# A change to a kernel

A Trainium2 kernel in raw Bass. Each change is traced through the code before it is run; then its result is given, and at the end why.

## The inputs

From the reference program:

~~~python
kernel_name = 'mk_xattn_ffn_d1_seqx_r4_475a6a'
~~~

The reference program's inputs, by name, type and shape:

~~~text
x: float32 [2, 512, 512]
ctx_2048: float32 [2, 1024, 512]
L0_xattn_q_w: float32 [512, 512]
L0_xattn_q_b: float32 [512]
L0_xattn_k_w: float32 [512, 512]
L0_xattn_k_b: float32 [512]
L0_xattn_v_w: float32 [512, 512]
L0_xattn_v_b: float32 [512]
L0_xattn_k_img_w: float32 [512, 512]
L0_xattn_k_img_b: float32 [512]
L0_xattn_v_img_w: float32 [512, 512]
L0_xattn_v_img_b: float32 [512]
L0_xattn_o_w: float32 [512, 512]
L0_xattn_o_b: float32 [512]
L0_xattn_norm_q_w: float32 [512]
L0_xattn_norm_k_w: float32 [512]
L0_xattn_norm_k_img_w: float32 [512]
L0_ffn_in_gamma: float32 [512]
L0_ffn_in_beta: float32 [512]
L0_ffn_agg_w: float32 [512, 512]
L0_ffn_agg_b: float32 [512]
L0_ffn_pn_gamma: float32 [512]
L0_ffn_pn_beta: float32 [512]
L0_ffn_d1_w: float32 [512, 2048]
L0_ffn_d1_b: float32 [2048]
L0_ffn_d2_w: float32 [2048, 512]
L0_ffn_d2_b: float32 [512]
L0_ffn_bc_w: float32 [512, 512]
L0_ffn_bc_b: float32 [512]
L0_ffn_gate_w: float32 [512, 512]
L0_ffn_gate_b: float32 [512]
L0_ffn_out_gamma: float32 [512]
L0_ffn_out_beta: float32 [512]
~~~

## The kernel

This version passes the check below. Parts that the changes do not touch are left out, as marked.

~~~python
from contextlib import ExitStack
import numpy as np
import concourse.bass as bass
from concourse import mybir
F32 = mybir.dt.float32
F32R = mybir.dt.float32r
ALU = mybir.AluOpType
ACT = mybir.ActivationFunctionType
AX = mybir.AxisListType
P = 128
D = 512
KC = D // P
NB = 2
TOK = 512
KEYS = 1024
IMG = 257
IMG_CHUNK = IMG // P
NH = 16
HD = D // NH
HPG = P // HD
NG = NH // HPG
QH = TOK // 2
NU = 2 * NB * NG
CH = KEYS // P
PAIRS = 6
NP = 2
XS = 6
LEAD = 4
HID = 2048
K_STEPS = 4
EPS_LN = 1e-5
EPS = 1e-6
SCALE = 1.0 / float(np.sqrt(np.float32(HD)))
COLS = ['L0_xattn_q_b', 'L0_xattn_k_b', 'L0_xattn_k_img_b', 'L0_xattn_norm_q_w', 'L0_xattn_norm_k_w',
        'L0_xattn_norm_k_img_w', 'L0_xattn_v_b', 'L0_xattn_v_img_b', 'L0_ffn_in_gamma', 'L0_ffn_in_beta',
        'L0_ffn_pn_gamma', 'L0_ffn_pn_beta']
QB, KB, KIB, NQ, NK, NKI, VB, VIB, ING, INB, PNG, PNB = range(len(COLS))
ROWS = ['L0_xattn_o_b', 'L0_ffn_gate_b', 'L0_ffn_out_gamma', 'L0_ffn_out_beta']
R_O, R_GATE, R_OG, R_OB = range(4)
def make_plan():
    plan = []
    add = lambda *e: plan.append(e)
    def proj(tile):
        kind = TILES[tile]
        for oc in range(KC):
            for piece in range(2 if kind[0] == 'k' and kind[2] == 0 else 1):
                add('proj', tile, oc, piece)
    def v(b, chunks):
        for c in chunks:
            add('v', b, c)
            if c == IMG_CHUNK:
                add('vimg', b)
            add('vstore', b, c)
# ... lines 54 to 95 left out
    add('phase2')
    add('load_v', 0)
    add('load', 1)
    add('load_v', 1)
    add('load', 2)
    ahead = 8 + LEAD
    extra = {}
    def at(step, *e):
        extra.setdefault(step, []).append(e)
    for k in range(4):
        base = 8 * 4 * (k + 1)
        at(base + 1, 'o', k, 0)
        at(base + 2, 'o', k, 1)
    s = 8 * 8 + 4
    at(s, 'ch_row')
    at(s + 2, 'ch_stat', 0)
    at(s + 3, 'ch_ln', 0)
    at(s + 3, 'ch_stat', 1)
    at(s + 4, 'ch_ln', 1)
    at(s + 4, 'ch_turn', 0)
    at(s + 5, 'ch_agg')
    at(s + 5, 'ch_stat', 2)
    s += 6
    for k in range(K_STEPS):
        at(s, 'ch_ln', 2 + k)
        at(s, 'ch_turn', 1 + k)
        at(s + 1, 'ch_d1', k)
        at(s + 3, 'ch_hT', k)
        at(s + 4, 'ch_d2', k)
        at(s + 5, 'ch_sum', k)
        if k < K_STEPS - 1:
            at(s + 5, 'ch_stat', 3 + k)
        s += 6
    at(s, 'ch_turn', 1 + K_STEPS)
    at(s + 1, 'ch_bc')
    at(s + 2, 'ch_spread', 0)
    at(s + 2, 'ch_spread', 1)
    s += 3
    for f in range(6):
        at(s, 'f_stat', f)
        at(s + 1, 'f_turn', f)
        at(s + 2, 'f_gate', f)
        at(s + 4, 'f_stat2', f)
        at(s + 5, 'f_out', f)
        if f == 1:
            at(s + 6, 'res2')
        s += 3
    for t in range(ahead):
        add('S1', t)
    last = max(max(extra), 8 * NU)
    for r in range(last + 1):
        if r < 8 * NU:
            add('S2', r)
            if r % 8 == 0 and r > 0 and r // 8 + 2 < NU:
                add('load', r // 8 + 2)
            if r % 8 == 1 and r // 8 + 1 < NU and r > 8:
                add('load_v', r // 8 + 1)
        if r + ahead < 8 * NU:
            add('S1', r + ahead)
        if 1 <= r <= 8 * NU:
            add('PV', r - 1)
            if r % 8 == 0:
                add('attn', r // 8 - 1)
        t = r + ahead
        if t % 8 == 0 and t <= 8 * NU:
            add('logs', t // 8 - 1)
        if t % 8 == 1 and t // 8 <= NU:
            add('shift', t // 8 - 1)
        if r < 12:
            add('late', r)
        for e in extra.get(r, []):
            if e != ('o', 3, 0) and e != ('o', 3, 1):
                plan.append(e)
    for n in range(2):
        add('o', 3, n)
        add('f_stat', 6 + n)
    for n in range(2):
        add('f_turn', 6 + n)
        add('f_gate', 6 + n)
    for n in range(2):
        add('f_stat2', 6 + n)
        add('f_out', 6 + n)
    first = [i for i, e in enumerate(plan) if e == ('S1', 8)][0]
    plan.insert(first + 1, ('logs', 0))
    first = [i for i, e in enumerate(plan) if e == ('S1', 9)][0]
    plan.insert(first + 1, ('shift', 0))
    return plan
TILES = [('q', 1), ('q', 0), ('k', 0, 0), ('k', 0, 1), ('k', 1, 0), ('k', 1, 1)]
SPLITS = ['wq', 'wki', 'wk', 'c00', 'c01', 'wvi', 'wv', 'c10', 'c11']
JOBS = {'xT': 'dve', 'proj': 'act', 'sumsq': 'act', 'v': 'act', 'vimg': 'act', 'shift': 'dve', 'o': 'dve',
        'ch_turn': 'dve', 'ch_agg': 'dve', 'ch_d1': 'dve', 'ch_hT': 'dve', 'ch_d2': 'dve', 'ch_sum': 'dve',
        'ch_bc': 'dve', 'ch_spread': 'dve', 'f_turn': 'act', 'f_gate': 'dve'}
SHARED_BANK = 7
def build(nc, T, out):
    plan = make_plan()
    jobs = [e for e in plan if e[0] in JOBS]
    job_at = {e: n for n, e in enumerate(jobs)}
    n_first = next(n for n, e in enumerate(jobs) if e[0] == 'shift')
    bank_of = [n % 8 if n < n_first else SHARED_BANK for n in range(len(jobs))]
    def emptied(n):
        eng = JOBS[jobs[n][0]]
        return eng, sum(JOBS[e[0]] == eng for e in jobs[:n + 1])
    def before_in_bank(bank, n):
        return max((m for m in range(n) if bank_of[m] == bank), default=None)
    def pieces(tile):
        kind = TILES[tile]
        if kind[0] == 'q':
            return [('wq', 0, 512, 0, 512, QB, None)]
        if kind[2] == 1:
            return [('wk', 0, 512, 0, 512, KB, NK)]
        return [('wki', 0, IMG + 1, 0, IMG, KIB, NKI), ('wk', IMG - 1, 512, IMG, 512, KB, NK)]
    def unit(u):
        k = u // NG
        return 1 - k // NB, k % NB, u % NG
    def pair_slot(u, j):
        n = 2 * u + j // 2
        return n % PAIRS, j % 2, n // PAIRS
    ctx = ExitStack()
    with ctx:
        base = (nc.sbuf_base + 63) // 64 * 64
        KB_ = 1024
        def sb(name, shape, dt, off):
            return nc.alloc_sbuf_tensor_at(name, shape, dt, offset=base + int(off))
        kst = sb("kst", [P, PAIRS, 2, KEYS], F32R, 0)
        qst = sb("qst", [P, PAIRS, 2, QH], F32R, 48 * KB_)
# ... lines 221 to 226 left out
        ident = sb("ident", [P, P], F32, o); o += 512
# ... lines 228 to 236 left out
        negc = sb("negc", [P, 2, 16], F32, o); o += 128
# ... lines 238 to 246 left out
        crow = sb("crow", [8, 2, QH], F32R, o); o += 2 * KB_
# ... lines 248 to 264 left out
        d1 = sb("d1", [P, KC, HID], F32, arena)
# ... lines 266 to 269 left out
        d2 = sb("d2", [P, HID // P, D], F32, arena + 64 * KB_)
# ... lines 271 to 274 left out
        hb = sb("hb", [P, D], F32, o + 4 * KB_)
        hT = sb("hT", [P, KC, P], F32, o + 6 * KB_)
        tT = sb("tT", [P, KC, 32], F32, o + 8 * KB_)
        x2n = sb("x2n", [P, D], F32, o)
        xTt = sb("xTt", [P, KC, P], F32, o + 2 * KB_)
        zt = sb("zt", [P, 2, D], F32, o + 4 * KB_)
        attT = sb("attT", [P, NG, QH], F32, rest + 17 * KB_)
        bcb1 = sb("bcb1", [P, D], F32, rest + 21 * KB_)
        x2s = sb("x2s", [P, XS, D], F32, rest + 23 * KB_)
        psum = ctx.enter_context(nc.psum_tensor("psum", [P, 8, 512], F32))
        score1 = psum[:, 0:4, :].rearrange("p (a b) n -> p a (b n)", a=2)
        score2 = psum[:, 4:6, :].rearrange("p b n -> p (b n)")
        PV_BANK = 6
        kscr = nc.dram_tensor("kscr", (2, NB, D, KEYS), F32).ap()
        qscr = nc.dram_tensor("qscr", (2, 2, D, NB * QH), F32).ap()
        vscr = nc.dram_tensor("vscr", (NB, CH, P, D), F32).ap()
        def sem(name):
            return ctx.enter_context(nc.semaphore(name))
        const_loaded = sem("const_loaded")
        ind_placed = sem("ind_placed")
        ind_ready = sem("ind_ready")
        x_loaded = [sem(f"x_loaded{i}") for i in range(2)]
# ... lines 297 to 302 left out
        job_done = sem("job_done")
# ... lines 304 to 316 left out
        shift_loaded = [sem(f"shift_loaded{i}") for i in range(2)]
# ... lines 318 to 328 left out
        late_loaded = {n: sem("loaded_" + n) for n in ('wo', 'wg', 'agg', 'd1', 'd2', 'bc')}
# ... lines 330 to 351 left out
        def stores_of(tiles):
            return 16 * (4 * tiles // 2)
# ... lines 354 to 356 left out
        def last_job(test):
            return max(n for n, e in enumerate(jobs) if test(e))
# ... lines 359 to 369 left out
        def _(sp):
            x_t = T['x'].rearrange("b (q p) d -> p b q d", p=P)
            def load_raw(i):
                name = SPLITS[i]
                if name[0] == 'w':
                    src = T[name].rearrange("(k p) n -> p k n", p=P)
                else:
                    c0 = int(name[1]) * KEYS + int(name[2]) * 512
                    src = T['ctxT'].rearrange("(k p) n -> p k n", p=P)[:, :, c0:c0 + 512]
                sp.dma_start(raw[:, i % 2], src).then_inc(raw_loaded[i % 2], 16)
# ... lines 380 to 386 left out
            def split(i):
                if i + 2 < len(SPLITS):
                    sp.wait_ge(lo_done, i + 1)
                    load_raw(i + 2)
# ... lines 391 to 400 left out
            def vstore(b, c):
                i = CH * b + c
                n = job_at[('vimg', b)] if c == IMG_CHUNK else job_at[('v', b, c)]
                sp.wait_ge(emptied_by['act'], emptied(n)[1])
                sp.dma_start(vscr[b, c], vbuf[:, i % 2, :]).then_inc(v_stored[i % 2], 16)
            def load(u):
                h, b, g = unit(u)
                if u == 0:
# ... lines 409 to 412 left out
                    sp.wait_ge(job_done, job_at[('xT', 0, 3)] + 1)
                    sp.wait_ge(lo_done, len(SPLITS))
                if u == 2:
                    for s in range(2):
                        sp.wait_ge(hl_stored[s], stores_of(6))
                for pp in range(2):
# ... lines 419 to 422 left out
                    else:
                        for jj in range(2):
                            sp.dma_start(kst[96:100, slot, jj, :].bitcast(F32), ind[:, :].bitcast(F32)).then_inc(ind_placed, 16)
                    r0 = P * g + 64 * pp
                    for part, row in ((0, 0), (0, 32), (1, 64)):
                        src = kscr[part, b, r0:r0 + 64, :].rearrange("(j d) n -> d j n", d=HD)
                        sp.dma_start(kst[row:row + 32, slot].bitcast(F32), src).then_inc(pair_loaded[slot], 16)
                    for part, row in ((0, 0), (1, 32), (0, 64)):
                        src = qscr[part, h, r0:r0 + 64, b * QH:(b + 1) * QH].rearrange("(j d) n -> d j n", d=HD)
                        sp.dma_start(qst[row:row + 32, slot].bitcast(F32), src).then_inc(pair_loaded[slot], 16)
            def load_v(u):
                h, b, g = unit(u)
                if u == 0:
                    for s in range(2):
                        sp.wait_ge(v_stored[s], 16 * CH)
                    sp.wait_ge(job_done, last_k + 1)
                if u >= 2:
                    sp.wait_ge(pv_done, 8 * (u - 1))
                sp.dma_start(vring[:, u % 2], vscr[b, :, :, P * g:P * (g + 1)].rearrange("c p n -> p c n")).then_inc(v_loaded[u % 2], 16)
            def shift(u):
                sp.wait_ge(emptied_by['dve'], emptied(job_at[('shift', u)])[1])
                for part in range(2):
                    for s in range(2):
                        for pp in range(2):
                            slot = pair_slot(u, 2 * pp)[0]
                            row = 96 + 2 * part + s
                            src = crow[4 * s + 2 * pp:4 * s + 2 * pp + 2, part, :]
                            sp.dma_start(qst[row:row + 1, slot].bitcast(F32), src.bitcast(F32)).then_inc(shift_loaded[u % 2], 16)
            def ch_row():
                sp.wait_ge(emptied_by['dve'], emptied(job_at[('o', 1, 1)])[1])
                sp.wait_ge(chx_zero, 1)
                for b in range(NB):
                    sp.dma_start(chx[b:b + 1, :], x2s[P - 1:P, 2 * b + 1, :]).then_inc(row_loaded, 16)
            def f_out(f):
                h, b, _ = unit(NG * (f // 2))
                sp.wait_ge(out_ready, f + 1)
                sp.dma_start(out.rearrange("b (q p) d -> b q p d", p=P)[b, 2 * h + f % 2], x2s[:, f % XS, :])\
                  .then_inc(slot_stored if f < 8 - XS else out_stored, 16)
            steps = {'split': split, 'norm': norm, 'vstore': vstore, 'load': load, 'load_v': load_v, 'shift': shift,
                     'ch_row': ch_row, 'f_out': f_out}
            for e in plan:
                if e[0] in steps:
                    steps[e[0]](*e[1:])
# ... lines 466 to 468 left out
        def _(pe):
            def open_bank(n):
                m = before_in_bank(bank_of[n], n)
                if m is not None:
                    eng, count = emptied(m)
                    pe.wait_ge(emptied_by[eng], count)
                return psum[:, bank_of[n], :]
            def xT(h, n):
                job = job_at[('xT', h, n)]
                ps = open_bank(job)
                if job == 0:
                    pe.wait_ge(const_loaded, 16 * n_const)
                pe.wait_ge(xn_done, 4 * (1 - h) + n + 1)
                for kc in range(KC):
                    mm = pe.transpose(ps[:, kc * P:(kc + 1) * P], xin[:, 4 * h + n, kc * P:(kc + 1) * P], ident[:, :])
                mm.then_inc(job_done, 1)
            def three_passes(ps, left, right):
                for kc in range(KC):
                    for a, b in ((0, 0), (0, 1), (1, 0)):
                        mm = pe.matmul(ps, left(a, kc), right(b, kc), start=(kc == 0 and a + b == 0), stop=(kc == KC - 1 and a == 1))
                return mm
            def proj(tile, oc, piece):
# ... lines 491 to 502 left out
                three_passes(ps[:, 0:c1 - c0], lambda a, kc: wt[:, a, kc, oc * P:(oc + 1) * P],
                             lambda a, kc: x[:, a, kc, c0:c1]).then_inc(job_done, 1)
            def sumsq(tile):
                ps = open_bank(job_at[('sumsq', tile)])
                if tile == 0:
                    pe.wait_ge(ones_ready, 1)
                pe.wait_ge(sumsq_added, tile + 1)
                pe.matmul(ps, inv_d[:, :].to_broadcast([P, P]), ssum[:, :], start=True, stop=True).then_inc(job_done, 1)
            def v_job(job, b, c, w):
                ps = open_bank(job)
                pe.wait_ge(lo_done, i_split[w] + 1)
                pe.wait_ge(lo_done, i_split[f"c{b}{c // 4}"] + 1)
                x = token_parts[c // 4]
                wt = w_parts[w]
                t0 = (c % 4) * P
                three_passes(ps, lambda a, kc: x[:, a, kc, t0:t0 + P], lambda a, kc: wt[:, a, kc, :]).then_inc(job_done, 1)
            def v(b, c):
                v_job(job_at[('v', b, c)], b, c, 'wvi' if c < IMG_CHUNK else 'wv')
            def vimg(b):
                v_job(job_at[('vimg', b)], b, IMG_CHUNK, 'wvi')
            def bank_before_attention(bank):
                eng, count = emptied(before_in_bank(bank, n_first))
                pe.wait_ge(emptied_by[eng], count)
            def S1(t):
                u, s = t // 8, t % 8
                j, qt = s // 2, s % 2
                slot, jj, rnd = pair_slot(u, j)
                if s % 4 == 0:
                    pe.wait_ge(pair_loaded[slot], 96 * (rnd + 1))
                if t < 2:
                    bank_before_attention(2 * t)
                    bank_before_attention(2 * t + 1)
                else:
                    pe.wait_ge(exp1_done, t - 1)
                for half in range(2):
                    mm = pe.matmul(score1[:, t % 2, half * 512:(half + 1) * 512], qst[0:96, slot, jj, qt * P:(qt + 1) * P],
                                   kst[0:96, slot, jj, half * 512:(half + 1) * 512], start=True, stop=True)
                mm.then_inc(s1_done, 1)
            def S2(r):
                u, c = r // 8, r % 8
                if r == 0:
                    pe.wait_ge(ind_placed, 16 * 2 * PAIRS)
                    bank_before_attention(4)
                    bank_before_attention(5)
                else:
                    pe.wait_ge(exp2_done, r)
                if c == 0:
                    pe.wait_ge(shift_loaded[u % 2], 16 * 8 * (u // 2 + 1))
                for j in range(HPG):
                    slot, jj, _ = pair_slot(u, j)
                    mm = pe.matmul(score2[:, j * QH:(j + 1) * QH], kst[0:100, slot, jj, c * P:(c + 1) * P],
                                   qst[0:100, slot, jj, :], start=True, stop=True)
                mm.then_inc(s2_done, 1)
            def PV(r):
                u, c = r // 8, r % 8
                if c == 0:
                    pe.wait_ge(v_loaded[u % 2], 16 * (u // 2 + 1))
                    if u == 0:
                        bank_before_attention(PV_BANK)
                    else:
                        pe.wait_ge(attn_done, u)
                pe.wait_ge(exp2_done, r + 1)
                for j in range(HPG):
                    mm = pe.matmul(psum[32 * j:32 * j + 32, PV_BANK, 0:QH], vring[:, u % 2, c, 32 * j:32 * j + 32],
                                   prob[:, r % NP, j * QH:(j + 1) * QH], start=(c == 0), stop=(c == 7))
                mm.then_inc(pv_done, 1)
            def shift(u):
                ps = open_bank(job_at[('shift', u)])
                pe.wait_ge(negc_done, u + 1)
                for qt in range(2):
                    mm = pe.transpose(ps[0:8, qt * P:(qt + 1) * P], negc[:, u % 2, qt * 8:qt * 8 + 8], ident[:, :])
                mm.then_inc(job_done, 1)
            def o(k, n):
                ps = open_bank(job_at[('o', k, n)])
                pe.wait_ge(attn_done, NG * (k + 1))
                if k == 0:
                    pe.wait_ge(late_loaded['wo'], 16)
                for g in range(NG):
                    mm = pe.matmul(ps, attT[:, g, n * P:(n + 1) * P], wo[:, g, :], start=(g == 0), stop=(g == NG - 1))
                mm.then_inc(job_done, 1)
            def ch_turn(i):
                ps = open_bank(job_at[('ch_turn', i)])
                src = chx
                if i == 1 + K_STEPS:
                    pe.wait_ge(emptied_by['dve'], emptied(job_at[('ch_sum', K_STEPS - 1)])[1])
                    src = th
                else:
                    pe.wait_ge(ch_norm, i + 2)
                for kc in range(KC):
                    mm = pe.transpose(ps[:, kc * 32:(kc + 1) * 32], src[:, kc * P:(kc + 1) * P], ident[0:32, 0:32])
                mm.then_inc(job_done, 1)
            def thin(ps, w):
                for kc in range(KC):
                    mm = pe.matmul(ps[0:32, :], tT[:, kc, :], w[:, kc, :], start=(kc == 0), stop=(kc == KC - 1))
                mm.then_inc(job_done, 1)
            def ch_agg():
                ps = open_bank(job_at[('ch_agg',)])
                pe.wait_ge(late_loaded['agg'], 16)
                thin(ps, aggbc)
            def ch_d1(k):
                ps = open_bank(job_at[('ch_d1', k)])
                if k == 0:
                    pe.wait_ge(late_loaded['d1'], 64)
                for kc in range(KC):
                    for j in range(4):
                        mm = pe.matmul(ps[32 * j:32 * j + 32, :], tT[:, kc, :], d1[:, kc, 512 * j:512 * (j + 1)],
                                       start=(kc == 0), stop=(kc == KC - 1))
                mm.then_inc(job_done, 1)
            def ch_hT(k):
                ps = open_bank(job_at[('ch_hT', k)])
                pe.wait_ge(gelu_done, k + 1)
                for m in range(4):
                    mm = pe.transpose(ps[:, m * P:(m + 1) * P], hb[:, m * P:(m + 1) * P], ident[:, :])
                mm.then_inc(job_done, 1)
            def ch_d2(k):
                ps = open_bank(job_at[('ch_d2', k)])
                if k == 0:
                    pe.wait_ge(late_loaded['d2'], 64)
                for j in range(4):
                    for m in range(4):
                        mm = pe.matmul(ps[32 * m:32 * m + 32, :], hT[:, m, 32 * j:32 * j + 32], d2[:, 4 * j + m, :],
                                       start=(j == 0), stop=(j == 3))
                mm.then_inc(job_done, 1)
            def ch_sum(k):
                ps = open_bank(job_at[('ch_sum', k)])
                pe.matmul(ps[0:32, :], sel[:, :], hb[:, :], start=True, stop=True).then_inc(job_done, 1)
            def ch_bc():
                ps = open_bank(job_at[('ch_bc',)])
                pe.wait_ge(late_loaded['bc'], 16)
                thin(ps, aggbc)
            def ch_spread(b):
                ps = open_bank(job_at[('ch_spread', b)])
                pe.wait_ge(emptied_by['dve'], emptied(job_at[('ch_bc',)])[1])
                pe.matmul(ps, ident[0:32, b:b + 1].to_broadcast([32, P]), chx[:, :], start=True, stop=True).then_inc(job_done, 1)
            def f_turn(f):
                ps = open_bank(job_at[('f_turn', f)])
                pe.wait_ge(x2n_done, f + 1)
                for kc in range(KC):
                    mm = pe.transpose(ps[:, kc * P:(kc + 1) * P], x2n[:, kc * P:(kc + 1) * P], ident[:, :])
                mm.then_inc(job_done, 1)
            def f_gate(f):
                ps = open_bank(job_at[('f_gate', f)])
                if f == 0:
                    pe.wait_ge(late_loaded['wg'], 16)
                for kc in range(KC):
                    mm = pe.matmul(ps, xTt[:, kc, :], wg[:, kc, :], start=(kc == 0), stop=(kc == KC - 1))
                mm.then_inc(job_done, 1)
            steps = {'xT': xT, 'proj': proj, 'sumsq': sumsq, 'v': v, 'vimg': vimg, 'S1': S1, 'S2': S2, 'PV': PV,
                     'shift': shift, 'o': o, 'ch_turn': ch_turn, 'ch_agg': ch_agg, 'ch_d1': ch_d1, 'ch_hT': ch_hT,
# ... lines 652 to 657 left out
        def _(act):
# ... lines 659 to 668 left out
            def link(ins):
                links[0] += 1
                ins.then_inc(act_order, 1)
                act.wait_ge(act_order, links[0])
            def rstd(dst, var, eps):
                link(act.activation(dst, var, ACT.Ln, bias=eps))
                return act.activation(dst, dst, ACT.Exp, scale=-0.5)
            def split(i):
                name = SPLITS[i]
                act.wait_ge(raw_loaded[i % 2], 16 * (i // 2 + 1))
                if name in split_after:
                    act.wait_ge(job_done, split_after[name] + 1)
                dst = w_parts[name] if name[0] == 'w' else token_parts[int(name[2])]
                act.activation(dst[:, 0], raw[:, i % 2], ACT.Copy).then_inc(hi_done, 1)
            def xstat(h):
                act.wait_ge(x_mean, 2 - h)
                rstd(rs[:, 4 * h:4 * h + 4], mv[:, 4 * h:4 * h + 4, 1], epsln[:, 0:1]).then_inc(x_rstd, 1)
# ... lines 686 to 700 left out
            def sumsq(tile):
# ... lines 702 to 706 left out
                n = emptied(job)[1]
                act.activation(r, psum[:, bank_of[job], :], ACT.Ln, bias=epsf[:, 0:1]).then_inc(emptied_by['act'], 1)
                act.wait_ge(emptied_by['act'], n)
                act.activation(r, r, ACT.Exp, scale=-0.5).then_inc(rms_done, 1)
            def v(b, c):
                i = CH * b + c
                job = job_at[('v', b, c)]
                if i >= 2:
                    act.wait_ge(v_stored[i % 2], 16 * (i // 2))
                act.wait_ge(job_done, job + 1)
                act.copy(vbuf[:, i % 2, :], psum[:, bank_of[job], :]).then_inc(emptied_by['act'], 1)
            def vimg(b):
                job = job_at[('vimg', b)]
                act.wait_ge(emptied_by['act'], emptied(job_at[('v', b, IMG_CHUNK)])[1])
                act.wait_ge(job_done, job + 1)
                act.copy(vbuf[0:1, (CH * b + IMG_CHUNK) % 2, :], psum[0:1, bank_of[job], :]).then_inc(emptied_by['act'], 1)
            def exp1(t):
                u, s = t // 8, t % 8
                j, qt = s // 2, s % 2
                act.wait_ge(max_done, t + 1)
                for st, (k0, k1) in enumerate(((0, IMG), (IMG, KEYS))):
                    col = qt * 8 + st * 4 + j
                    s1 = score1[:, t % 2, k0:k1]
                    ins = act.activation(s1, s1, ACT.Exp, bias=negm[:, u % 2, col:col + 1], accum_out=esum[:, u % 2, col:col + 1])
                ins.then_inc(exp1_done, 1)
            def S1(t):
                if t >= 1:
                    exp1(t - 1)
                if t == 8 * NU - 1:
                    exp1(t)
            def S2(r):
                act.wait_ge(s2_done, r + 1)
                if r >= NP:
                    act.wait_ge(pv_done, r - NP + 1)
                act.activation(prob[:, r % NP, :], score2, ACT.Exp).then_inc(exp2_done, 1)
            def logs(u):
                act.wait_ge(exp1_done, 8 * (u + 1))
                act.activation(lnl[:, u % 2, :], esum[:, u % 2, :], ACT.Ln).then_inc(ln_done, 1)
            def ch_stat(i):
                act.wait_ge(ch_stats, i + 1)
                rstd(crs[0:32, :], cmv[0:32, 1:2], (epsln if i == 0 else epsf)[0:32, 0:1]).then_inc(ch_rstd, 1)
            def ch_d1(k):
                act.wait_ge(gelu_in, k + 1)
                act.activation(hb[:, :], hb[:, :], ACT.Gelu).then_inc(gelu_done, 1)
                act.preload_act_table_set("natural_log_exp_and_others")
            def f_stat(f):
                act.wait_ge(f_stats, f_stat_count[('f_stat', f)])
                rstd(frs[:, f % 2, 0:1], fmv[:, f % 2, 0, 1:2], epsln[:, 0:1]).then_inc(f_rstd, 1)
            def f_turn(f):
                job = job_at[('f_turn', f)]
                act.wait_ge(job_done, job + 1)
                act.copy(xTt[:].rearrange("p k n -> p (k n)"), psum[:, bank_of[job], :]).then_inc(emptied_by['act'], 1)
            def f_gate(f):
                z = zt[:, f % 2, :]
                act.wait_ge(z_ready, f + 1)
                act.activation(z, z, ACT.Exp, scale=-1.0).then_inc(z_exp, 1)
                act.wait_ge(z_clamped, f + 1)
                link(act.activation(z, z, ACT.Ln, bias=1.0))
                act.activation(z, z, ACT.Exp, scale=-1.0).then_inc(gate_done, 1)
            def f_stat2(f):
                act.wait_ge(f_stats, f_stat_count[('f_stat2', f)])
                rstd(frs[:, f % 2, 1:2], fmv[:, f % 2, 1, 1:2], epsf[:, 0:1]).then_inc(f_rstd, 1)
            act.preload_act_table_set("natural_log_exp_and_others")
            act.wait_ge(ones_ready, 1)
            act.wait_ge(const_loaded, 16 * n_const)
            steps = {'split': split, 'xstat': xstat, 'proj': proj, 'sumsq': sumsq, 'v': v, 'vimg': vimg, 'S1': S1,
                     'S2': S2, 'logs': logs, 'ch_stat': ch_stat, 'ch_d1': ch_d1, 'f_stat': f_stat, 'f_turn': f_turn,
                     'f_gate': f_gate, 'f_stat2': f_stat2}
            for e in plan:
                if e[0] in steps:
                    steps[e[0]](*e[1:])
        @block.vector
        def _(dve):
            links = [0]
            def link(ins):
                links[0] += 1
                ins.then_inc(dve_order, 1)
                dve.wait_ge(dve_order, links[0])
# ... lines 785 to 791 left out
            def stats(src, st, mean_var):
                link(dve.bn_stats(st, src))
                return dve.bn_aggr(mean_var, st)
            def split(i):
                name = SPLITS[i]
                dst = w_parts[name] if name[0] == 'w' else token_parts[int(name[2])]
                dve.wait_ge(hi_done, i + 1)
                dve.tensor_tensor(dst[:, 1], raw[:, i % 2], dst[:, 0], ALU.subtract).then_inc(lo_done, 1)
            def xstat(h):
                dve.wait_ge(x_loaded[h], 32)
                for n in range(4):
                    dve.bn_stats(bst[:, 4 * h + n, :], xin[:, 4 * h + n, :]).then_inc(dve_order, 1)
                links[0] += 4
                dve.wait_ge(dve_order, links[0])
                for n in range(4):
                    ins = dve.bn_aggr(mv[:, 4 * h + n, :], bst[:, 4 * h + n, :])
                ins.then_inc(x_mean, 1)
            def xnorm(h):
                dve.wait_ge(x_mean, 2 - h)
                dve.wait_ge(x_rstd, 2 - h)
                for n in range(4):
                    i = 4 * h + n
                    dve.tensor_scalar(xin[:, i, :], xin[:, i, :], mv[:, i, 0:1], rs[:, i:i + 1], ALU.subtract, ALU.mult)\
                       .then_inc(xn_done, 1)
            def xT(h, n):
                job = job_at[('xT', h, n)]
                dve.wait_ge(job_done, job + 1)
                src = psum[:, bank_of[job], :].rearrange("p (k n) -> p k n", k=KC)
                dst = token_parts[1 - h]
                cols = slice(n * P, (n + 1) * P)
                link(dve.tensor_copy(dst[:, 0, :, cols], src))
                dve.tensor_tensor(dst[:, 1, :, cols], src, dst[:, 0, :, cols], ALU.subtract).then_inc(emptied_by['dve'], 1)
            def norm(tile):
                kind = TILES[tile]
                dve.wait_ge(rms_done, tile + 1)
                for oc in range(KC):
# ... lines 828 to 836 left out
                    dve.tensor_tensor(hl[:, n % 2, 1, :], x, hl[:, n % 2, 0, :], ALU.subtract).then_inc(norm_done, 1)
            def S1(t):
                u, s = t // 8, t % 8
                j, qt = s // 2, s % 2
                dve.wait_ge(s1_done, t + 1)
                for st, (k0, k1) in enumerate(((0, IMG), (IMG, KEYS))):
                    col = qt * 8 + st * 4 + j
                    ins = dve.tensor_reduce(negm[:, u % 2, col:col + 1], score1[:, t % 2, k0:k1], AX.X, ALU.max, negate=True)
                ins.then_inc(max_done, 1)
            def attn(u):
                g = u % NG
                dve.wait_ge(pv_done, 8 * (u + 1))
                if u >= NG and g == 0:
                    dve.wait_ge(job_done, job_at[('o', u // NG - 1, 1)] + 1)
                dve.tensor_scalar(attT[:, g, :], psum[:, PV_BANK, 0:QH], vbias[:, g:g + 1], None, ALU.add).then_inc(attn_done, 1)
            def shift(u):
                job = job_at[('shift', u)]
                dve.wait_ge(ln_done, u + 1)
                dve.wait_ge(max_done, 8 * (u + 1))
                dve.tensor_tensor(negc[:, u % 2, :], negm[:, u % 2, :], lnl[:, u % 2, :], ALU.subtract).then_inc(negc_done, 1)
                if u >= 1:
                    dve.wait_ge(shift_loaded[(u - 1) % 2], 16 * 8 * ((u + 1) // 2))
                dve.wait_ge(job_done, job + 1)
                src = psum[0:8, bank_of[job], 0:QH]
                link(dve.tensor_copy(crow[:, 0, :], src))
                dve.tensor_tensor(crow[:, 1, :], src, crow[:, 0, :], ALU.subtract).then_inc(emptied_by['dve'], 1)
            def o(k, n):
                job = job_at[('o', k, n)]
                f = 2 * k + n
                dve.wait_ge(res_ready, f + 1)
                dve.wait_ge(job_done, job + 1)
                dve.tensor_tensor(x2s[:, f % XS, :], psum[:, bank_of[job], :], x2s[:, f % XS, :], ALU.add).then_inc(emptied_by['dve'], 1)
            def ch_stat(i):
                src = chx if i < 2 else th
                if i == 0:
                    dve.wait_ge(row_loaded, 32)
                elif i == 1:
                    dve.wait_ge(ch_norm, 1)
                else:
                    job = job_at[('ch_agg',)] if i == 2 else job_at[('ch_sum', i - 3)]
                    dve.wait_ge(emptied_by['dve'], emptied(job)[1])
                stats(src[:, :], cst[0:32, :], cmv[0:32, :]).then_inc(ch_stats, 1)
            def ch_ln(i):
                src = chx if i < 2 else th
                dve.wait_ge(ch_stats, i + 1)
                dve.wait_ge(ch_rstd, i + 1)
                dve.tensor_scalar(chx[:, :], src[:, :], cmv[0:32, 0:1], crs[0:32, 0:1], ALU.subtract, ALU.mult).then_inc(ch_norm, 1)
            def ch_turn(i):
                job = job_at[('ch_turn', i)]
                dve.wait_ge(job_done, job + 1)
                for kc in range(KC):
                    src = psum[:, bank_of[job], kc * 32:(kc + 1) * 32]
                    if i == 1 + K_STEPS:
                        ins = dve.tensor_copy(tT[:, kc, :], src)
                    else:
                        ga, be = (ING, INB) if i == 0 else (PNG, PNB)
                        ins = dve.tensor_scalar(tT[:, kc, :], src, colp[:, ga, kc:kc + 1], colp[:, be, kc:kc + 1], ALU.mult, ALU.add)
                ins.then_inc(emptied_by['dve'], 1)
            def ch_agg():
                job = job_at[('ch_agg',)]
                dve.wait_ge(job_done, job + 1)
                dve.tensor_tensor(th[:, :], psum[0:32, bank_of[job], :], chrow[32:64, :], ALU.add).then_inc(emptied_by['dve'], 1)
            def ch_d1(k):
                job = job_at[('ch_d1', k)]
                dve.wait_ge(job_done, job + 1)
                dve.tensor_tensor(hb[:, :], psum[:, bank_of[job], :], d1b[:, :], ALU.add).then_inc(gelu_in, 1)
                dve.wait_ge(gelu_in, k + 1)
                dve.engine_nop().then_inc(emptied_by['dve'], 1)
            def ch_hT(k):
                job = job_at[('ch_hT', k)]
                dve.wait_ge(job_done, job + 1)
                dve.tensor_copy(hT[:].rearrange("p k n -> p (k n)"), psum[:, bank_of[job], :]).then_inc(emptied_by['dve'], 1)
            def ch_d2(k):
                job = job_at[('ch_d2', k)]
                dve.wait_ge(job_done, job + 1)
                dve.tensor_copy(hb[:, :], psum[:, bank_of[job], :]).then_inc(emptied_by['dve'], 1)
            def ch_sum(k):
                job = job_at[('ch_sum', k)]
                dve.wait_ge(tb_ready, k + 1)
                dve.wait_ge(job_done, job + 1)
                dve.tensor_tensor(th[:, :], psum[0:32, bank_of[job], :], th[:, :], ALU.add).then_inc(emptied_by['dve'], 1)
            def ch_bc():
                job = job_at[('ch_bc',)]
                dve.wait_ge(job_done, job + 1)
                dve.tensor_tensor(chx[:, :], psum[0:32, bank_of[job], :], chrow[64:96, :], ALU.add).then_inc(emptied_by['dve'], 1)
            def ch_spread(b):
                job = job_at[('ch_spread', b)]
                dve.wait_ge(job_done, job + 1)
                dve.tensor_copy((bcb0, bcb1)[b][:, :], psum[:, bank_of[job], :]).then_inc(emptied_by['dve'], 1)
            def f_stat(f):
                dve.wait_ge(emptied_by['dve'], emptied(job_at[('o', f // 2, f % 2)])[1])
                stats(x2s[:, f % XS, :], fst[:, f % 2, 0, :], fmv[:, f % 2, 0, :]).then_inc(f_stats, 1)
            def f_turn(f):
                if f >= 1:
                    dve.wait_ge(mix_done, f)
                dve.wait_ge(f_stats, f_stat_count[('f_stat', f)])
                dve.wait_ge(f_rstd, f_stat_count[('f_stat', f)])
                dve.tensor_scalar(x2n[:, :], x2s[:, f % XS, :], fmv[:, f % 2, 0, 0:1], frs[:, f % 2, 0:1], ALU.subtract, ALU.mult)\
                   .then_inc(x2n_done, 1)
            def f_gate(f):
                job = job_at[('f_gate', f)]
                if f >= 2:
                    dve.wait_ge(out_ready, f - 1)
                dve.wait_ge(job_done, job + 1)
                dve.tensor_tensor(zt[:, f % 2, :], psum[:, bank_of[job], :], rows[:, R_GATE, :], ALU.add).then_inc(z_ready, 1)
                dve.wait_ge(z_ready, f + 1)
                dve.engine_nop().then_inc(emptied_by['dve'], 1)
            def f_stat2(f):
                dve.wait_ge(mix_done, f + 1)
                stats(zt[:, f % 2, :], fst[:, f % 2, 1, :], fmv[:, f % 2, 1, :]).then_inc(f_stats, 1)
            def f_out(f):
                z = zt[:, f % 2, :]
                dve.wait_ge(f_stats, f_stat_count[('f_stat2', f)])
                dve.wait_ge(f_rstd, f_stat_count[('f_stat2', f)])
                dve.wait_ge(x2b_ready, f + 1)
                link(dve.tensor_scalar(z, z, fmv[:, f % 2, 1, 0:1], frs[:, f % 2, 1:2], ALU.subtract, ALU.mult))
                link(dve.tensor_tensor(z, z, rows[:, R_OG, :], ALU.mult))
                dve.tensor_tensor(x2s[:, f % XS, :], z, x2s[:, f % XS, :], ALU.add).then_inc(out_ready, 1)
# ... lines 955 to 963 left out
        def _(pool):
            links = [0]
            def link(ins):
                links[0] += 1
                ins.then_inc(pool_order, 1)
                pool.wait_ge(pool_order, links[0])
            def sumsq(tile):
                pool.wait_ge(emptied_by['act'], emptied(job_at[('proj', tile, KC - 1, len(pieces(tile)) - 1)])[1])
                if tile >= 1:
                    pool.wait_ge(job_done, job_at[('sumsq', tile - 1)] + 1)
                link(pool.tensor_tensor(ssum[:, :], sq4[:, 0, :], sq4[:, 1, :], ALU.add))
                link(pool.tensor_tensor(ssum[:, :], ssum[:, :], sq4[:, 2, :], ALU.add))
                pool.tensor_tensor(ssum[:, :], ssum[:, :], sq4[:, 3, :], ALU.add).then_inc(sumsq_added, 1)
            def load_res(f):
                h, b, _ = unit(NG * (f // 2))
                pool.dma_start(x2s[:, f % XS, :], T['x'][b, (2 * h + f % 2) * P:(2 * h + f % 2 + 1) * P, :]).then_inc(res_loaded, 16)
            def add_o_bias(f):
                pool.tensor_tensor(x2s[:, f % XS, :], x2s[:, f % XS, :], rows[:, R_O, :], ALU.add).then_inc(res_ready, 1)
            def res2():
                pool.wait_ge(slot_stored, 16 * (8 - XS))
                for f in range(XS, 8):
                    load_res(f)
                pool.wait_ge(res_loaded, 16 * 8)
                for f in range(XS, 8):
                    add_o_bias(f)
            def phase2():
                pool.wait_ge(job_done, last_v + 1)
                for s in range(2):
                    pool.wait_ge(hl_stored[s], stores_of(6))
                    pool.wait_ge(v_stored[s], 16 * CH)
                pool.wait_ge(ind_placed, 16 * 2 * PAIRS)
                for f in range(XS):
                    load_res(f)
                pool.dma_start(wo[:], T['wo'].rearrange("(k p) n -> p k n", p=P)).then_inc(late_loaded['wo'], 16)
            def late(i):
                if i == 0:
# ... lines 1000 to 1002 left out
                elif i == 1:
                    pool.dma_start(aggbc[:], T['agg'].rearrange("(k p) n -> p k n", p=P)).then_inc(late_loaded['agg'], 16)
                elif i == 2:
                    pool.dma_start(wg[:], T['wg'].rearrange("(k p) n -> p k n", p=P)).then_inc(late_loaded['wg'], 16)
                elif i < 7:
                    kc = i - 3
                    pool.dma_start(d1[:, kc, :], T['d1'][kc * P:(kc + 1) * P, :]).then_inc(late_loaded['d1'], 16)
                elif i < 11:
                    c = 4 * (i - 7)
                    pool.dma_start(d2[:, c:c + 4, :], T['d2'][c * P:(c + 4) * P, :].rearrange("(k p) n -> p k n", p=P))\
                        .then_inc(late_loaded['d2'], 16)
                else:
                    pool.wait_ge(max_done, 24)
                    pool.memset(chx[:, :], 0.0).then_inc(chx_zero, 1)
            def ch_d1(k):
                pool.wait_ge(ch_norm, 3 + k)
                pool.tensor_tensor(th[:, :], th[:, :], chrow[0:32, :], ALU.add).then_inc(tb_ready, 1)
            def ch_d2(k):
                if k == 0:
                    pool.dma_start(aggbc[:], T['bc'].rearrange("(k p) n -> p k n", p=P)).then_inc(late_loaded['bc'], 16)
            def f_turn(f):
                pool.wait_ge(x2n_done, f + 1)
                pool.tensor_tensor(x2s[:, f % XS, :], x2s[:, f % XS, :], rows[:, R_OB, :], ALU.add).then_inc(x2b_ready, 1)
            def f_gate(f):
                h, b, _ = unit(NG * (f // 2))
                z = zt[:, f % 2, :]
                pool.wait_ge(z_exp, f + 1)
                pool.tensor_scalar(z, z, 1e18, 0.0, ALU.min, ALU.max).then_inc(z_clamped, 1)
# ... lines 1031 to 1040 left out
def kernel(**inputs):
# ... lines 1042 to 1048 left out
    host = {
# ... lines 1050 to 1059 left out
        'ident': eye, 'ind': ind, 'sel': np.tile(eye[:32, :32], (4, 1)),
# ... lines 1061 to 1063 left out
    T = {n: nc.dram_tensor(n, a.shape, F32, kind="ExternalInput").ap() for n, a in arrays.items()}
    out = nc.dram_tensor("out", (NB, TOK, D), F32, kind="ExternalOutput").ap()
# ... lines 1066 to 1069 left out
~~~

## The check

Each version is built for the chip and then run in the instruction-level simulator with its race detector on. The run must end, and the outputs must be finite and agree with the reference within bounds. A version can fail by a data race, a semaphore race, a deadlock, NaN or inf, wrong values, a read of memory that it has not written, or a refusal by the build. The simulator fills memory that was never written with NaN and refuses most reads of bytes that still belong to an earlier tile. The race detector takes semaphore waits and drains, with what follows from them, as order. Queue order serves between TensorE's matmuls and transposes, except in the row-tile case below; on another engine it does not order a compute instruction's write after an earlier compute instruction's read, whatever the distance. It also counts as data races, when nothing orders them, two engines on one PSUM bank and 32-partition quadrant, reads included; two matmuls from different row tiles of one tiling mode into one bank and quadrant; and two Pool instructions in which different Q7 cores both read or both write the same 16 partitions, the cores being counted from each operand's start partition. A wait on an engine's compute instruction covers its earlier compute instructions. Most reads of SBUF or PSUM bytes last written under another tensor's name are refused, padding included.

## Change 1, to the kernel above

~~~diff
--- before.py
+++ after.py
@@ -28,6 +28,7 @@
 LEAD = 4
 HID = 2048
 K_STEPS = 4
+CHUNKS = 2
 EPS_LN = 1e-5
 EPS = 1e-6
 SCALE = 1.0 / float(np.sqrt(np.float32(HD)))
@@ -118,14 +119,21 @@
     s += 6
     for k in range(K_STEPS):
         at(s, 'ch_ln', 2 + k)
-        at(s, 'ch_turn', 1 + k)
-        at(s + 1, 'ch_d1', k)
-        at(s + 3, 'ch_hT', k)
-        at(s + 4, 'ch_d2', k)
-        at(s + 5, 'ch_sum', k)
+        at(s + 1, 'ch_turn', 1 + k)
+        s += 2
+        for kc in range(KC):
+            at(s + kc // CHUNKS, 'ch_d1', k, kc)
+        s += KC // CHUNKS
+        at(s, 'ch_gelu', k)
+        at(s + 1, 'ch_hT', k)
+        s += 2
+        for m in range(KC):
+            at(s + m // CHUNKS, 'ch_d2', k, m)
+        s += KC // CHUNKS
+        at(s, 'ch_sum', k)
         if k < K_STEPS - 1:
-            at(s + 5, 'ch_stat', 3 + k)
-        s += 6
+            at(s, 'ch_stat', 3 + k)
+        s += 1
     at(s, 'ch_turn', 1 + K_STEPS)
     at(s + 1, 'ch_bc')
     at(s + 2, 'ch_spread', 0)
@@ -150,8 +158,6 @@
                 add('load', r // 8 + 2)
             if r % 8 == 1 and r // 8 + 1 < NU and r > 8:
                 add('load_v', r // 8 + 1)
-        if r + ahead < 8 * NU:
-            add('S1', r + ahead)
         if 1 <= r <= 8 * NU:
             add('PV', r - 1)
             if r % 8 == 0:
@@ -166,6 +172,8 @@
         for e in extra.get(r, []):
             if e != ('o', 3, 0) and e != ('o', 3, 1):
                 plan.append(e)
+        if t < 8 * NU:
+            add('S1', t)
     for n in range(2):
         add('o', 3, n)
         add('f_stat', 6 + n)
@@ -185,13 +193,18 @@
 JOBS = {'xT': 'dve', 'proj': 'act', 'sumsq': 'act', 'v': 'act', 'vimg': 'act', 'shift': 'dve', 'o': 'dve',
         'ch_turn': 'dve', 'ch_agg': 'dve', 'ch_d1': 'dve', 'ch_hT': 'dve', 'ch_d2': 'dve', 'ch_sum': 'dve',
         'ch_bc': 'dve', 'ch_spread': 'dve', 'f_turn': 'act', 'f_gate': 'dve'}
+PV_BANK = 6
 SHARED_BANK = 7
 def build(nc, T, out):
     plan = make_plan()
-    jobs = [e for e in plan if e[0] in JOBS]
+    jobs = [e for e in plan if e[0] in JOBS and not (e[0] in ('ch_d1', 'ch_d2') and e[2] < KC - 1)]
+    for n, e in enumerate(plan):
+        if e[0] in ('ch_d1', 'ch_d2') and e[2] == 0:
+            within = [x for x in plan[n:plan.index((e[0], e[1], KC - 1))] if x[0] in JOBS and x[:2] != e[:2]]
+            assert all(x[0] == 'shift' for x in within), within
     job_at = {e: n for n, e in enumerate(jobs)}
     n_first = next(n for n, e in enumerate(jobs) if e[0] == 'shift')
-    bank_of = [n % 8 if n < n_first else SHARED_BANK for n in range(len(jobs))]
+    bank_of = [n % 8 if n < n_first else PV_BANK if jobs[n][0] == 'shift' else SHARED_BANK for n in range(len(jobs))]
     def emptied(n):
         eng = JOBS[jobs[n][0]]
         return eng, sum(JOBS[e[0]] == eng for e in jobs[:n + 1])
@@ -284,7 +297,6 @@
         psum = ctx.enter_context(nc.psum_tensor("psum", [P, 8, 512], F32))
         score1 = psum[:, 0:4, :].rearrange("p (a b) n -> p a (b n)", a=2)
         score2 = psum[:, 4:6, :].rearrange("p b n -> p (b n)")
-        PV_BANK = 6
         kscr = nc.dram_tensor("kscr", (2, NB, D, KEYS), F32).ap()
         qscr = nc.dram_tensor("qscr", (2, 2, D, NB * QH), F32).ap()
         vscr = nc.dram_tensor("vscr", (NB, CH, P, D), F32).ap()
@@ -441,13 +453,11 @@
                 sp.dma_start(vring[:, u % 2], vscr[b, :, :, P * g:P * (g + 1)].rearrange("c p n -> p c n")).then_inc(v_loaded[u % 2], 16)
             def shift(u):
                 sp.wait_ge(emptied_by['dve'], emptied(job_at[('shift', u)])[1])
+                slot = pair_slot(u, 0)[0]
                 for part in range(2):
-                    for s in range(2):
-                        for pp in range(2):
-                            slot = pair_slot(u, 2 * pp)[0]
-                            row = 96 + 2 * part + s
-                            src = crow[4 * s + 2 * pp:4 * s + 2 * pp + 2, part, :]
-                            sp.dma_start(qst[row:row + 1, slot].bitcast(F32), src.bitcast(F32)).then_inc(shift_loaded[u % 2], 16)
+                    row = 96 + 2 * part
+                    sp.dma_start(qst[row:row + 2, slot:slot + 2].rearrange("s a b n -> s (a b) n").bitcast(F32),
+                                 crow[:, part, :].bitcast(F32)).then_inc(shift_loaded[u % 2], 16)
             def ch_row():
                 sp.wait_ge(emptied_by['dve'], emptied(job_at[('o', 1, 1)])[1])
                 sp.wait_ge(chx_zero, 1)
@@ -547,7 +557,7 @@
                 else:
                     pe.wait_ge(exp2_done, r)
                 if c == 0:
-                    pe.wait_ge(shift_loaded[u % 2], 16 * 8 * (u // 2 + 1))
+                    pe.wait_ge(shift_loaded[u % 2], 16 * 2 * (u // 2 + 1))
                 for j in range(HPG):
                     slot, jj, _ = pair_slot(u, j)
                     mm = pe.matmul(score2[:, j * QH:(j + 1) * QH], kst[0:100, slot, jj, c * P:(c + 1) * P],
@@ -570,7 +580,7 @@
                 ps = open_bank(job_at[('shift', u)])
                 pe.wait_ge(negc_done, u + 1)
                 for qt in range(2):
-                    mm = pe.transpose(ps[0:8, qt * P:(qt + 1) * P], negc[:, u % 2, qt * 8:qt * 8 + 8], ident[:, :])
+                    mm = pe.transpose(ps[0:8, QH + qt * P:QH + (qt + 1) * P], negc[:, u % 2, qt * 8:qt * 8 + 8], ident[:, :])
                 mm.then_inc(job_done, 1)
             def o(k, n):
                 ps = open_bank(job_at[('o', k, n)])
@@ -599,30 +609,34 @@
                 ps = open_bank(job_at[('ch_agg',)])
                 pe.wait_ge(late_loaded['agg'], 16)
                 thin(ps, aggbc)
-            def ch_d1(k):
-                ps = open_bank(job_at[('ch_d1', k)])
-                if k == 0:
-                    pe.wait_ge(late_loaded['d1'], 64)
-                for kc in range(KC):
-                    for j in range(4):
-                        mm = pe.matmul(ps[32 * j:32 * j + 32, :], tT[:, kc, :], d1[:, kc, 512 * j:512 * (j + 1)],
-                                       start=(kc == 0), stop=(kc == KC - 1))
-                mm.then_inc(job_done, 1)
+            def ch_d1(k, kc):
+                ps = psum[:, SHARED_BANK, :]
+                if kc == 0:
+                    open_bank(job_at[('ch_d1', k, KC - 1)])
+                    if k == 0:
+                        pe.wait_ge(late_loaded['d1'], 64)
+                for j in range(4):
+                    mm = pe.matmul(ps[32 * j:32 * j + 32, :], tT[:, kc, :], d1[:, kc, 512 * j:512 * (j + 1)],
+                                   start=(kc == 0), stop=(kc == KC - 1))
+                if kc == KC - 1:
+                    mm.then_inc(job_done, 1)
             def ch_hT(k):
                 ps = open_bank(job_at[('ch_hT', k)])
                 pe.wait_ge(gelu_done, k + 1)
                 for m in range(4):
                     mm = pe.transpose(ps[:, m * P:(m + 1) * P], hb[:, m * P:(m + 1) * P], ident[:, :])
                 mm.then_inc(job_done, 1)
-            def ch_d2(k):
-                ps = open_bank(job_at[('ch_d2', k)])
-                if k == 0:
-                    pe.wait_ge(late_loaded['d2'], 64)
-                for j in range(4):
-                    for m in range(4):
-                        mm = pe.matmul(ps[32 * m:32 * m + 32, :], hT[:, m, 32 * j:32 * j + 32], d2[:, 4 * j + m, :],
-                                       start=(j == 0), stop=(j == 3))
-                mm.then_inc(job_done, 1)
+            def ch_d2(k, j):
+                ps = psum[:, SHARED_BANK, :]
+                if j == 0:
+                    open_bank(job_at[('ch_d2', k, KC - 1)])
+                    if k == 0:
+                        pe.wait_ge(late_loaded['d2'], 64)
+                for m in range(4):
+                    mm = pe.matmul(ps[32 * m:32 * m + 32, :], hT[:, m, 32 * j:32 * j + 32], d2[:, 4 * j + m, :],
+                                   start=(j == 0), stop=(j == 3))
+                if j == KC - 1:
+                    mm.then_inc(job_done, 1)
             def ch_sum(k):
                 ps = open_bank(job_at[('ch_sum', k)])
                 pe.matmul(ps[0:32, :], sel[:, :], hb[:, :], start=True, stop=True).then_inc(job_done, 1)
@@ -745,7 +759,7 @@
             def ch_stat(i):
                 act.wait_ge(ch_stats, i + 1)
                 rstd(crs[0:32, :], cmv[0:32, 1:2], (epsln if i == 0 else epsf)[0:32, 0:1]).then_inc(ch_rstd, 1)
-            def ch_d1(k):
+            def ch_gelu(k):
                 act.wait_ge(gelu_in, k + 1)
                 act.activation(hb[:, :], hb[:, :], ACT.Gelu).then_inc(gelu_done, 1)
                 act.preload_act_table_set("natural_log_exp_and_others")
@@ -770,7 +784,7 @@
             act.wait_ge(ones_ready, 1)
             act.wait_ge(const_loaded, 16 * n_const)
             steps = {'split': split, 'xstat': xstat, 'proj': proj, 'sumsq': sumsq, 'v': v, 'vimg': vimg, 'S1': S1,
-                     'S2': S2, 'logs': logs, 'ch_stat': ch_stat, 'ch_d1': ch_d1, 'f_stat': f_stat, 'f_turn': f_turn,
+                     'S2': S2, 'logs': logs, 'ch_stat': ch_stat, 'ch_gelu': ch_gelu, 'f_stat': f_stat, 'f_turn': f_turn,
                      'f_gate': f_gate, 'f_stat2': f_stat2}
             for e in plan:
                 if e[0] in steps:
@@ -855,9 +869,9 @@
                 dve.wait_ge(max_done, 8 * (u + 1))
                 dve.tensor_tensor(negc[:, u % 2, :], negm[:, u % 2, :], lnl[:, u % 2, :], ALU.subtract).then_inc(negc_done, 1)
                 if u >= 1:
-                    dve.wait_ge(shift_loaded[(u - 1) % 2], 16 * 8 * ((u + 1) // 2))
-                dve.wait_ge(job_done, job + 1)
-                src = psum[0:8, bank_of[job], 0:QH]
+                    dve.wait_ge(shift_loaded[(u - 1) % 2], 16 * 2 * ((u + 1) // 2))
+                dve.wait_ge(job_done, job + 1)
+                src = psum[0:8, bank_of[job], QH:2 * QH]
                 link(dve.tensor_copy(crow[:, 0, :], src))
                 dve.tensor_tensor(crow[:, 1, :], src, crow[:, 0, :], ALU.subtract).then_inc(emptied_by['dve'], 1)
             def o(k, n):
@@ -896,8 +910,10 @@
                 job = job_at[('ch_agg',)]
                 dve.wait_ge(job_done, job + 1)
                 dve.tensor_tensor(th[:, :], psum[0:32, bank_of[job], :], chrow[32:64, :], ALU.add).then_inc(emptied_by['dve'], 1)
-            def ch_d1(k):
-                job = job_at[('ch_d1', k)]
+            def ch_d1(k, kc):
+                if kc < KC - 1:
+                    return
+                job = job_at[('ch_d1', k, KC - 1)]
                 dve.wait_ge(job_done, job + 1)
                 dve.tensor_tensor(hb[:, :], psum[:, bank_of[job], :], d1b[:, :], ALU.add).then_inc(gelu_in, 1)
                 dve.wait_ge(gelu_in, k + 1)
@@ -906,8 +922,10 @@
                 job = job_at[('ch_hT', k)]
                 dve.wait_ge(job_done, job + 1)
                 dve.tensor_copy(hT[:].rearrange("p k n -> p (k n)"), psum[:, bank_of[job], :]).then_inc(emptied_by['dve'], 1)
-            def ch_d2(k):
-                job = job_at[('ch_d2', k)]
+            def ch_d2(k, j):
+                if j < KC - 1:
+                    return
+                job = job_at[('ch_d2', k, KC - 1)]
                 dve.wait_ge(job_done, job + 1)
                 dve.tensor_copy(hb[:, :], psum[:, bank_of[job], :]).then_inc(emptied_by['dve'], 1)
             def ch_sum(k):
@@ -1014,11 +1032,13 @@
                 else:
                     pool.wait_ge(max_done, 24)
                     pool.memset(chx[:, :], 0.0).then_inc(chx_zero, 1)
-            def ch_d1(k):
+            def ch_d1(k, kc):
+                if kc > 0:
+                    return
                 pool.wait_ge(ch_norm, 3 + k)
                 pool.tensor_tensor(th[:, :], th[:, :], chrow[0:32, :], ALU.add).then_inc(tb_ready, 1)
-            def ch_d2(k):
-                if k == 0:
+            def ch_d2(k, j):
+                if k == 0 and j == 0:
                     pool.dma_start(aggbc[:], T['bc'].rearrange("(k p) n -> p k n", p=P)).then_inc(late_loaded['bc'], 16)
             def f_turn(f):
                 pool.wait_ge(x2n_done, f + 1)
~~~

### Trace

1. The diff in order.
- `CHUNKS = 2` is added; `ch_turn` moves one step later.
- `ch_d1` and `ch_d2` become four plan entries each; `ch_gelu` is a new ACT entry.
- In the main loop, `add('S1', r + ahead)` is removed from before `PV` and `add('S1', t)` is added at the end of the iteration.
- `jobs` keeps only the last piece of each `ch_d1`/`ch_d2`; an assertion is added; `shift` jobs after the prologue go to `PV_BANK` (6) instead of bank 7.
- The SP `shift` issues 2 DMAs instead of 8; the `shift_loaded` targets change from `16 * 8` to `16 * 2`.
- The PE `shift` writes columns 256..511 of partitions 0..7, and the DVE reads them there.
- The PE, DVE and Pool bodies of `ch_d1`/`ch_d2` are adapted; the ACT `ch_d1` is renamed `ch_gelu`.

2. Schedule of the chunks. `s` starts at 68 and is 74 at k = 0. Each trip takes 2+2+2+2+1 = 9 steps, so `s` is 74, 83, 92, 101. `ch_d1` falls at 76-77, 85-86, 94-95, 103-104, and `ch_d2` at 80-81, 89-90, 98-99, 107-108. The `o` entries fall at 33, 34, 65, 66, 97, 98. At step 98, `('o', 2, 1)` was put in the list first, so it precedes `ch_d2(2, 0)`. The `f` steps start at 113. Only `shift` entries can fall inside a chunked group, so the assertion holds.

3. Do the chunked groups keep bank 7 to themselves? `open_bank(job_at[('ch_d1', k, KC - 1)])` is called at `kc == 0`, and the job increments once, at `kc == KC - 1`. A `shift` job inside the group precedes it in `jobs`, as it does in PE order, so the `job_done` numbers agree. `shift` no longer uses bank 7. This closes.

4. The SP `shift`. `pair_slot(u, 0)[0]` is 2u % 6, that is 0, 2 or 4, and the second pair is the next slot, so `slot:slot + 2` stays below 6. Source partition 4s + j maps to row s and pair index j, both 8 × 256 elements. Two DMAs give 32 per unit on `shift_loaded[u % 2]`. PE waits for 32·(u // 2 + 1), and DVE at unit u for 32·((u + 1) // 2). For u = 1 that is 32 on semaphore 0, and for u = 2 it is 32 on semaphore 1. The counts agree.

5. The moved `S1`. The old iteration order was S2, loads, S1(t), PV, attn, logs, shift, late, extras. The new one is S2, loads, PV, attn, logs, shift, late, extras, S1(t). Which consumer in the same iteration needed S1(t) before it? `logs` is added by `if t % 8 == 0 and t <= 8 * NU: add('logs', t // 8 - 1)`. On ACT it begins with `act.wait_ge(exp1_done, 8 * (u + 1))`. With u = t // 8 - 1 the target is exactly t.

6. Who supplies those increments? ACT's own `S1(t)` runs `exp1(t - 1)`, and each `exp1` increments `exp1_done` once. After ACT has issued S1(0)..S1(n), exp1(0)..exp1(n - 1) have been issued, which gives at most n increments. The extra `exp1(t)` exists only for t = 127.

7. By hand. The prologue with `ahead` = 12 adds S1(0)..S1(11), so 11 exps are issued. `logs(0)` is inserted right after S1(8), where exp1(7) has been issued; its target of 8 is met. Then r = 0, 1, 2, 3 add S1(12)..S1(15) at their ends, so exp1(14) is the last one issued and `exp1_done` reaches 15. At r = 4, t = 16 and `logs(1)` comes before S1(16). Its target is 8·2 = 16.

8. Can any other queue raise `exp1_done` to 16? The increment is on `ins` inside ACT's `exp1`, and the missing one is exp1(15), issued by ACT's S1(16), which stands after `logs(1)` in the plan. Every engine walks the plan in order. ACT therefore waits for an instruction behind its own wait. In the old order S1(16) came first, so exp1(15) was already issued. A middle trip behaves alike: at r = 60, t = 72 and `logs(8)` wants 72 where only 71 were issued. The last, `logs(15)` at t = 128, would be met through the extra exp1(127), but is never reached. The omitted parts of `make_plan` come before this loop and do not place S1(16) earlier, since the loop itself adds it.

9. The others behind ACT. DVE `shift(1)` waits for `ln_done` 2, which `logs(1)` would give. PE `shift(1)` waits for `negc_done` 2. PE S2(5) needs `exp2_done` 5, and PE does not get past `shift(1)`. SP's `shift(1)` waits for DVE. ACT, PE, DVE and SP stop near r = 4 to 5.

10. The shared bank 6. `shift(u)` for u ≥ 1 stands at r = 8(u - 1) + 5, after PV(r - 1) with c = 4, so the PV group is open with c = 5, 6, 7 to come. Does DVE's read of `psum[0:8, 6, 256:512]` precede PV(r)? PV(r) at c = 5 waits only for `exp2_done`; `attn_done` is waited on at c == 0 alone. Nothing orders the DVE read against a PE write in bank 6, quadrant 0. The Trainium skill's PSUM page says different columns of the same bank and quadrant still collide. It also says a `first_mm` write clears the written bits of the whole bank in its quadrant. If the transposes carry that flag, head 0's partial sum would be overwritten by the c = 5 matmul.

11. Is that collision reached? For `shift(0)`, PV(0) follows `exp2_done` ≥ 1, which follows S2(0), which follows `shift_loaded[0]` and so the DVE read: ordered. The first unordered case is `shift(1)`, whose PE transposes wait for `negc_done` 2. That in turn needs `logs(1)`, so the collision lies behind the stopped wait.

12. Ranking. The ACT self-wait at `logs(1)` (target 16, only 15 reachable) holds on every schedule and comes first. The bank 6 conflict and possible lost partial sums come later, behind it. The forecast is a deadlock.

Verdict before the run: it deadlocks (chance of passing: 2 in 100).

### Result

The version deadlocked.

~~~text
DeadlockException: Deadlock detected!
simulate(): machine quiescent with 47 timeline(s) still parked — deadlock:
  core 0 I-1436: parked on SemWait { wait: SyncWait { sync_type: semaphore, id: 134, ant_name: Some("negc_done"), wait_mode: sem_ge_imm, wait_value: Some(2), wait_reg: None }, receive_overhead_ns: 29 }
  core 0 I-280: parked on SemWait { wait: SyncWait { sync_type: semaphore, id: 114, ant_name: Some("emptied_by_dve"), wait_mode: sem_ge_imm, wait_value: Some(10), wait_reg: None }, receive_overhead_ns: 0 }
  core 0 I-3795: parked on SemWait { wait: SyncWait { sync_type: semaphore, id: 132, ant_name: Some("exp1_done"), wait_mode: sem_ge_imm, w
~~~

## Trying a fix

Steps 5 to 8 found it: `negc_done` 2 at I-1436 and the cut `exp1_done` wait follow from `logs(1)` preceding S1(16). A repair puts `logs` after S1. Step 10's open bank 6 group is mended too: `shift` returns to bank 7, with chunked groups timed around it.

~~~diff
--- before.py
+++ after.py
@@ -119,4 +119,6 @@
     s += 6
     for k in range(K_STEPS):
+        if s % 4 == 2:
+            s += 1
         at(s, 'ch_ln', 2 + k)
         at(s + 1, 'ch_turn', 1 + k)
@@ -164,6 +166,4 @@
                 add('attn', r // 8 - 1)
         t = r + ahead
-        if t % 8 == 0 and t <= 8 * NU:
-            add('logs', t // 8 - 1)
         if t % 8 == 1 and t // 8 <= NU:
             add('shift', t // 8 - 1)
@@ -175,4 +175,6 @@
         if t < 8 * NU:
             add('S1', t)
+        if t % 8 == 0 and t <= 8 * NU:
+            add('logs', t // 8 - 1)
     for n in range(2):
         add('o', 3, n)
@@ -202,8 +204,8 @@
         if e[0] in ('ch_d1', 'ch_d2') and e[2] == 0:
             within = [x for x in plan[n:plan.index((e[0], e[1], KC - 1))] if x[0] in JOBS and x[:2] != e[:2]]
-            assert all(x[0] == 'shift' for x in within), within
+            assert not within, within
     job_at = {e: n for n, e in enumerate(jobs)}
     n_first = next(n for n, e in enumerate(jobs) if e[0] == 'shift')
-    bank_of = [n % 8 if n < n_first else PV_BANK if jobs[n][0] == 'shift' else SHARED_BANK for n in range(len(jobs))]
+    bank_of = [n % 8 if n < n_first else SHARED_BANK for n in range(len(jobs))]
     def emptied(n):
         eng = JOBS[jobs[n][0]]
~~~

S1(16) now issues exp1(15) before `logs(1)` wants 16. Trips start at 75, 84, 93 and 103, so groups begin at 77, 81, 86, 90, 95, 99, 105 and 109; shifts at 77, 85, 93, 101 and 109 precede or miss them, as do the `o` jobs at 97 and 98. The stricter assertion checks this. The risk left is a left-out line tied to the old order, or the merged DMAs' element order; a pass is likelier. Chance of passing: 82 in 100.

The patched version passed the check.

The pass confirms that `logs` behind `S1` ends the deadlock, and that the patched version agrees with the reference in the simulator; it was not run on a chip. It cures the fault. The return to `SHARED_BANK`, the `s % 4 == 2` delay and `assert not within, within` were not tested alone. Given up are the `shift` place in `PV_BANK` and one step before the first and the last `K_STEPS` trip.

## Why change 1 failed

The rule is that a queue cannot pass a wait whose missing increment only a later instruction of that same queue gives. `exp1_done` is raised by ACT alone, so what counts is ACT's own order in the plan. Before the change, S1(t) stood ahead of `logs` in each iteration that adds both, which supplied the last increment.

On the chip the Trainium skill's PSUM page gives ScalarE a strict FIFO queue, and its debugging page names unsatisfiable semaphore waits as a cause of hangs.

The trace in hindsight. The forecast was right, and steps 5 to 8 decided it.

One wording in step 1 is too narrow: "`shift` jobs after the prologue go to `PV_BANK`". `shift(0)` follows S1(9), inside the prologue of S1(0) to S1(11), and also gets bank 6, since its index equals `n_first`. Step 11 treats it so.

The bank 6 conflict of steps 10 and 11 was never reached in a run, and whether the transposes carry `first_mm` stays open. The patched version removes the conflict by giving each `shift` bank 7 again, with the chunked groups timed so that none falls inside them.

To carry over. When a plan entry is moved within an iteration of a list that every engine walks in order, recount, for each entry it now follows, the waits whose increments it gives, directly or through another engine. Here the increment came from the moved entry, and came too late.
